# A change to a kernel

A Trainium2 kernel in Tile. Each change is traced through the code before it is run; then its result is given, and at the end why.

## The inputs

From the reference program:

~~~python
kernel_name = 'mk_pixart_seq_d1_seqx_r2_67aa4b'
~~~

The reference program's inputs, by name, type and shape:

~~~text
x: float32 [16, 1024, 512]
ctx_1024: float32 [16, 64, 512]
cond_1024: float32 [16, 512]
L0_xcond_Wq: float32 [512, 512]
L0_xcond_bq: float32 [512]
L0_xcond_Wkv: float32 [512, 1024]
L0_xcond_bkv: float32 [1024]
L0_xcond_Wp: float32 [512, 512]
L0_xcond_bp: float32 [512]
L0_xcond_Wss_q: float32 [512, 1024]
L0_xcond_bss_q: float32 [1024]
L0_xcond_Wss_kv: float32 [512, 1024]
L0_xcond_bss_kv: float32 [1024]
~~~

## The kernel

This version passes the check below.

~~~python
import math
from contextlib import ExitStack
import concourse.bass as bass
import concourse.tile as tile
from concourse import mybir
from concourse._compat import with_exitstack
from concourse.masks import make_identity
F32 = mybir.dt.float32
AF = mybir.ActivationFunctionType
ALU = mybir.AluOpType
AX = mybir.AxisListType
PSUM = bass.MemoryType.PSUM
P = 128
EPS = 1e-5
@with_exitstack
def cross_attention_block(
    ctx: ExitStack,
    tc: tile.TileContext,
    x: bass.AP,
    context: bass.AP,
    cond: bass.AP,
    w_q: bass.AP,
    b_q: bass.AP,
    w_kv: bass.AP,
    b_kv: bass.AP,
    w_p: bass.AP,
    b_p: bass.AP,
    w_ss_q: bass.AP,
    b_ss_q: bass.AP,
    w_ss_kv: bass.AP,
    b_ss_kv: bass.AP,
    out: bass.AP,
):
    nc = tc.nc
    B, LQ, H = x.shape
    LKV = context.shape[1]
    NH = 16
    DH = H // NH
    NC = H // P
    HPC = P // DH
    TB = 512
    NT = TB // P
    BPB = LQ // TB
    NB = B * BPB
    NJ = TB // 32
    HK = LKV // 2
    SCALE = 1.0 / math.sqrt(DH)
    assert H == 512 and 2 * LKV == P and BPB == 2 and NC == 4 and HPC == 4 and B == 16
    const = ctx.enter_context(tc.tile_pool(name="const", bufs=1))
    xpool = ctx.enter_context(tc.tile_pool(name="xpool", bufs=2))
    hpool = ctx.enter_context(tc.tile_pool(name="hpool", bufs=1))
    qpool = ctx.enter_context(tc.tile_pool(name="qpool", bufs=2))
    big = ctx.enter_context(tc.tile_pool(name="big", bufs=1))
    rpool = ctx.enter_context(tc.tile_pool(name="rpool", bufs=1))
    opool = ctx.enter_context(tc.tile_pool(name="opool", bufs=1))
    kvpool = ctx.enter_context(tc.tile_pool(name="kvpool", bufs=1))
    dram = ctx.enter_context(tc.tile_pool(name="dram", bufs=2, space=bass.MemoryType.DRAM))
    small = ctx.enter_context(tc.tile_pool(name="small", bufs=3))
    ps_s = ctx.enter_context(tc.tile_pool(name="ps_s", bufs=2, space=PSUM))
    ps_m = ctx.enter_context(tc.tile_pool(name="ps_m", bufs=1, space=PSUM))
    ctx.enter_context(tc.manual_schedule())
    nc.scalar.preload_act_table_set("natural_log_exp_and_others")
    ring = [0, 1, 2, 3]
    def bank(name, k=None):
        if k is None:
            k = ring.pop(0)
            ring.append(k)
        return ps_m.tile([P, TB], F32, tag=f"mm{k}", name=name)
    early = opool.tile([P, NC, TB], F32, tag="ot", name="early").rearrange("p c n -> p (c n)")
    room = [0]
    def early_tile(p, n):
        room[0] += n
        return early[:p, room[0] - n : room[0]]
    c_sb = early_tile(B, H)
    nc.sync.dma_start(c_sb, cond)
    ctx_tiles, x_tiles, r_tiles = {}, {}, {}
    def load_context(b):
        t = kvpool.tile([P, H], F32, tag="ctx", name=f"ctx_{b}")
        nc.sync.dma_start(t, context[b : b + 2].rearrange("b k h -> (b k) h"))
        ctx_tiles[b] = t
    def rows_of(a, i):
        b, s = divmod(i, BPB)
        return a[b, s * TB : (s + 1) * TB, :].rearrange("(t p) h -> p t h", p=P)
    def load_x(i):
        t = xpool.tile([P, NT, H], F32, tag="x", name=f"x_{i}")
        nc.sync.dma_start(t, rows_of(x, i))
        x_tiles[i] = t
    def load_residual(i):
        tag = "r" if i < NB - 1 else "x"
        r = xpool.tile([P, NT, H], F32, tag=tag, name=f"r_{i}")
        nc.sync.dma_start(r, rows_of(x, i))
        r_tiles[i] = r
    w_ss = {}
    def load_scale_shift(name, w):
        for j in range(2):
            t = big.tile([P, NC, H], F32, tag=f"big{len(w_ss)}", name=f"wss_{name}_{j}")
            nc.sync.dma_start(t, w[:, j * H : (j + 1) * H].rearrange("(c p) o -> p c o", p=P))
            w_ss[name, j] = t
    load_x(0)
    NBR = 6 * NC
    brow = early_tile(NBR, P)
    at = 0
    for src, n in ((b_ss_q, 2 * NC), (b_ss_kv, 2 * NC), (b_q, NC), (b_kv[0:H], NC)):
        nc.sync.dma_start(brow[at : at + n, :], src.rearrange("(r f) -> r f", f=P))
        at += n
    load_scale_shift("q", w_ss_q)
    w_q_sb = const.tile([P, NC, H], F32, name="w_q_sb")
    nc.sync.dma_start(w_q_sb, w_q.rearrange("(c p) o -> p c o", p=P))
    load_context(0)
    load_x(1)
    load_scale_shift("kv", w_ss_kv)
    w_kv_sb = const.tile([P, NC, 2 * H], F32, name="w_kv_sb")
    nc.sync.dma_start(w_kv_sb, w_kv.rearrange("(c p) o -> p c o", p=P))
    b_v_sb = const.tile([P, P], F32, name="b_v_sb")
    for c in range(NC):
        nc.sync.dma_start(
            b_v_sb[c * 32 : (c + 1) * 32, :],
            b_kv[H + c * P : H + (c + 1) * P].rearrange("(o h) -> o h", o=1).to_broadcast([32, P]),
        )
    b_p_sb = const.tile([P, H], F32, name="b_p_sb")
    w_p_sb = const.tile([P, NC, H], F32, name="w_p_sb")
    def load_projection_bias():
        nc.sync.dma_start(b_p_sb, b_p.rearrange("(o h) -> o h", o=1).to_broadcast([P, H]))
    def load_projection():
        nc.sync.dma_start(w_p_sb, w_p.rearrange("(c p) o -> p c o", p=P))
    ident = const.tile([P, P], F32, name="ident")
    make_identity(nc, ident)
    eps_sb = const.tile([P, 1], F32, name="eps_sb")
    nc.vector.memset(eps_sb, EPS)
    ln_half = const.tile([P, 1], F32, name="ln_half")
    nc.vector.memset(ln_half, -math.log(2.0))
    BW = 32
    silu_t = early_tile(P, NC * BW).rearrange("p (c b) -> p c b", c=NC)
    nc.vector.memset(silu_t, 0.0)
    pc = bank("pc")
    for c in range(NC):
        nc.tensor.transpose(
            pc[:, c * B : (c + 1) * B], c_sb[:, c * P : (c + 1) * P], ident[:B, :B]
        )
    pcv = pc[:, : NC * B].rearrange("p (c b) -> p c b", c=NC)
    den = early_tile(P, NC * B).rearrange("p (c b) -> p c b", c=NC)
    nc.scalar.activation(den, pcv, AF.Exp, scale=-1.0)
    nc.vector.tensor_scalar_add(den, den, 1.0)
    nc.vector.reciprocal(den, den)
    nc.vector.tensor_tensor(silu_t[:, :, :B], pcv, den, ALU.mult)
    bias_t = const.tile([P, NBR], F32, name="bias_t")
    bq_t = bias_t[:, 4 * NC : 5 * NC]
    bk_t = bias_t[:, 5 * NC : 6 * NC]
    def biases():
        pb = bank("pb")
        nc.tensor.transpose(pb[:, :NBR], brow, ident[:NBR, :NBR])
        nc.vector.tensor_copy(bias_t, pb[:, :NBR])
    ss, ssr = {}, {}
    def scale_shift_rows(name, h):
        pss = bank(f"pss_{name}_{h}")
        for c in range(NC):
            for p in range(NC):
                nc.tensor.matmul(
                    pss[32 * p : 32 * p + 32, :P],
                    lhsT=silu_t[:, c, :],
                    rhs=w_ss[name, h][:, c, p * P : (p + 1) * P],
                    start=(c == 0),
                    stop=(c == NC - 1),
                )
        ssr[name, h] = early_tile(P, P)
        nc.vector.tensor_copy(ssr[name, h], pss[:, :P])
    def scale_shift(name, off, h):
        pst = bank(f"pst_{name}_{h}")
        nc.tensor.transpose(pst[:, :P], ssr.pop((name, h)), ident)
        if h == 0:
            ss[name] = const.tile([P, 2 * NC, BW], F32, name=f"ss_{name}")
        at = h * NC
        t = ss[name][:, at : at + NC, :]
        nc.vector.tensor_tensor(
            t,
            pst[:, :P].rearrange("f (p b) -> f p b", p=NC),
            bias_t[:, off + at : off + at + NC].unsqueeze(2).to_broadcast([P, NC, BW]),
            ALU.add,
        )
        if h == 0:
            nc.vector.tensor_scalar_add(t, t, 1.0)
    def row_stats(mv, r):
        bs = small.tile([P, 6], F32, tag="bs", name="bs")
        nc.vector.bn_stats(bs, r)
        nc.vector.bn_aggr(mv, bs)
    def rstd_of(mv, n, tag, apart):
        most = NT + 1 if tag == "q" else 1
        rstd = small.tile([P, 2, most], F32, tag=f"rstd{tag}", name=f"rstd{tag}")
        work = small.tile([P, 4, most], F32, tag=f"work{tag}", name=f"work{tag}")
        whole, rstd, work = rstd, rstd[:, :, :n], work[:, :, :n]
        half, w, ve, minus = (work[:, k, :] for k in range(4))
        mean, var = mv[:, :, 0], mv[:, :, 1]
        nc.scalar.activation(half, var, AF.Ln, bias=eps_sb)
        nc.scalar.activation(half, half, AF.Exp, scale=-0.5, bias=ln_half)
        if apart:
            nc.scalar.activation(w, half, AF.Square, scale=2.0)
            nc.scalar.activation(ve, var, AF.Identity, bias=eps_sb)
            nc.scalar.mul(minus, mean, -1.0)
            nc.gpsimd.tensor_tensor(w, ve, w, ALU.mult)
            nc.gpsimd.tensor_scalar(w, w, -1.0, 3.0, ALU.mult, ALU.add)
            nc.gpsimd.tensor_tensor(rstd[:, 0, :], w, half, ALU.mult)
            nc.gpsimd.tensor_tensor(rstd[:, 1, :], rstd[:, 0, :], minus, ALU.mult)
        else:
            tt = nc.vector.scalar_tensor_tensor
            tt(w, half, -4.0, half, ALU.mult, ALU.mult)
            tt(w, var, EPS, w, ALU.add, ALU.mult)
            tt(rstd[:, 0, :], w, 3.0, half, ALU.add, ALU.mult)
            tt(rstd[:, 1, :], rstd[:, 0, :], -1.0, mean, ALU.mult, ALU.mult)
        return whole
    q_mv, q_rstd, kv_rstd = {}, {}, {}
    def q_stats(i, ts=range(NT), kvb=None):
        if ts[0] == 0:
            q_mv[i] = small.tile([P, NT + 1, 2], F32, tag="mvq", name=f"mvq_{i}")
        for t in ts:
            row_stats(q_mv[i][:, t, :], x_tiles[i][:, t, :])
        if kvb is not None:
            row_stats(q_mv[i][:, NT, :], ctx_tiles[kvb])
    def q_scale(i, kvb=None):
        n = NT if kvb is None else NT + 1
        q_rstd[i] = rstd_of(q_mv.pop(i)[:, :n, :], n, "q", i > 1)
        if kvb is not None:
            kv_rstd[kvb] = (q_rstd[i], NT)
    kv_mv = {}
    def kv_stats(b):
        kv_mv[b] = small.tile([P, 1, 2], F32, tag="mvk", name=f"mvk_{b}")
        row_stats(kv_mv[b][:, 0, :], ctx_tiles[b])
    def kv_scale(b):
        kv_rstd[b] = (rstd_of(kv_mv.pop(b), 1, "k", b > 0), 0)
    def normalise(dst, src, rstd, j):
        nc.scalar.activation(
            dst, src, AF.Identity, bias=rstd[:, 1, j : j + 1], scale=rstd[:, 0, j : j + 1]
        )
    def hidden(i, ts):
        for t in ts:
            normalise(x_tiles[i][:, t, :], x_tiles[i][:, t, :], q_rstd[i], t)
    def residual(i, ts=range(NT)):
        for t in ts:
            nc.gpsimd.tensor_add(r_tiles[i][:, t, :], r_tiles[i][:, t, :], b_p_sb)
    k_tiles, v_tiles, xk_tiles, hk_tiles = {}, {}, {}, {}
    def context_hidden(b):
        hk = kvpool.tile([P, H], F32, tag="hk", name=f"hk_{b}")
        normalise(hk, ctx_tiles.pop(b), *kv_rstd.pop(b))
        hk_tiles[b] = hk
    def spare(name):
        return ps_s.tile([P, 2, TB], F32, tag="s", name=name)[:, 0, :]
    def context_turned(b, pt):
        hk = hk_tiles.pop(b)
        for c in range(NC):
            nc.tensor.transpose(pt[:, c * P : (c + 1) * P], hk[:, c * P : (c + 1) * P], ident)
        xk_tiles[b] = kvpool.tile([P, NC, P], F32, tag="xk", name=f"xk_{b}")
    pkt_tiles = {}
    def context_scaled(b):
        pkt_tiles[b] = spare(f"pkt_{b}")
        context_turned(b, pkt_tiles[b])
    def by_batch(t):
        return t.rearrange("p c (j k) -> p c j k", j=2)
    def of_batches(b, at):
        t = ss["kv"][:, at : at + NC, b : b + 2]
        return t.unsqueeze(3).to_broadcast([P, NC, 2, LKV])
    def context_scale(b):
        pt = pkt_tiles.pop(b).rearrange("p (c k) -> p c k", c=NC)
        nc.vector.tensor_tensor(by_batch(xk_tiles[b]), by_batch(pt), of_batches(b, 0), ALU.mult)
    def context_shift(b):
        xk = by_batch(xk_tiles[b])
        nc.gpsimd.tensor_tensor(xk, xk, of_batches(b, NC), ALU.add)
    def context_features(b):
        pt = bank(f"pkt_{b}")
        context_turned(b, pt)
        xk = xk_tiles[b]
        sk = ss["kv"]
        for c in range(NC):
            for j in range(2):
                at = c * P + j * LKV
                nc.scalar.activation(
                    xk[:, c, j * LKV : (j + 1) * LKV],
                    pt[:, at : at + LKV],
                    AF.Identity,
                    scale=sk[:, c, b + j : b + j + 1],
                    bias=sk[:, NC + c, b + j : b + j + 1],
                )
    pk_tiles = {}
    def key_products(b, pk):
        xk = xk_tiles[b]
        pk_tiles[b] = pk
        for o in range(NC):
            for c in range(NC):
                nc.tensor.matmul(
                    pk[:, o * P : (o + 1) * P],
                    lhsT=w_kv_sb[:, c, o * P : (o + 1) * P],
                    rhs=xk[:, c, :],
                    start=(c == 0),
                    stop=(c == NC - 1),
                )
    def key_tiles(b):
        pk = pk_tiles.pop(b)
        kt = kvpool.tile([P, NC, P], F32, tag="kt", name=f"kt_{b}", bufs=2)
        nc.vector.tensor_tensor(
            kt,
            pk.rearrange("p (c k) -> p c k", c=NC),
            bk_t.unsqueeze(2).to_broadcast([P, NC, P]),
            ALU.add,
        )
        for j in range(2):
            k_tiles[b + j] = kt[:, :, j * LKV : (j + 1) * LKV]
    pv_tiles = {}
    def keys(b):
        key_products(b, bank(f"pk_{b}"))
        key_tiles(b)
    def value_products(b, pv=None):
        xk = xk_tiles.pop(b)
        pv = bank(f"pv_{b}") if pv is None else pv
        pv = pv.rearrange("p (j z f) -> p j z f", j=2, z=2)
        for j in range(2):
            for z in range(2):
                at = j * LKV + z * HK
                for k in range(NC):
                    for c in range(NC):
                        nc.tensor.matmul(
                            pv[c * 32 : (c + 1) * 32, j, z, :],
                            lhsT=xk[:, k, at : at + HK],
                            rhs=w_kv_sb[:, k, H + c * P : H + (c + 1) * P],
                            start=(k == 0),
                            stop=(k == NC - 1),
                        )
        pv_tiles[b] = pv
    def value_tiles(b):
        pv = pv_tiles.pop(b)
        for j in range(2):
            vt = kvpool.tile([P, 2, P], F32, tag="vt", name=f"vt_{b + j}", bufs=4)
            nc.vector.tensor_tensor(
                vt, pv[:, j], b_v_sb.unsqueeze(1).to_broadcast([P, 2, P]), ALU.add
            )
            v_tiles[b + j] = vt
    xt_tiles, qt_tiles, wq_tiles, ht_tiles = {}, {}, {}, {}
    bqs = const.tile([P, NC, BW], F32, name="bqs")
    bqs_rows = early_tile(P, P)
    def query_bias_rows():
        pbq = bank("pbq")
        for c in range(NC):
            for o in range(NC):
                nc.tensor.matmul(
                    pbq[32 * o : 32 * o + 32, :P],
                    lhsT=ss["q"][:, NC + c, :],
                    rhs=w_q_sb[:, c, o * P : (o + 1) * P],
                    start=(c == 0),
                    stop=(c == NC - 1),
                )
        nc.vector.tensor_copy(bqs_rows, pbq[:, :P])
    def query_bias():
        pbt = bank("pbt")
        nc.tensor.transpose(pbt[:, :P], bqs_rows, ident)
        nc.vector.tensor_tensor(
            bqs,
            pbt[:, :P].rearrange("p (o b) -> p o b", o=NC),
            bq_t.unsqueeze(2).to_broadcast([P, NC, BW]),
            ALU.add,
        )
    def query_weights(b):
        t = qpool.tile([P, NC, H], F32, tag="wq", name=f"wq_{b}")
        for c in range(NC):
            scale = ss["q"][:, c, b : b + 1]
            if b == 0 and c % 2:
                nc.vector.tensor_scalar_mul(t[:, c, :], w_q_sb[:, c, :], scale)
            else:
                nc.scalar.mul(t[:, c, :], w_q_sb[:, c, :], scale)
        wq_tiles[b] = t
    def turn(i, ts):
        if ts[0] == 0:
            ht_tiles[i] = hpool.tile([P, 4, NC, NT, 32], F32, tag="ht", name=f"ht_{i}")
        for t in ts:
            nc.vector.transpose(
                ht_tiles[i][:, :, :, t, :].rearrange("p k c b -> p c k b"),
                x_tiles[i][:, t, :].rearrange("p (c k b) -> p c k b", c=NC, k=4),
            )
        if ts[-1] == NT - 1:
            x_tiles.pop(i)
    def move(i):
        ht = ht_tiles.pop(i)
        xt = qpool.tile([P, 4, NC, NT * 32], F32, tag="xt", name=f"xt_{i}")
        for k in range(4):
            for g in range(4):
                (nc.scalar if i == 1 and k > 1 else nc.sync).dma_start(
                    xt[32 * k : 32 * k + 32, g],
                    ht[32 * g : 32 * g + 32, k].rearrange("p c t b -> p c (t b)"),
                )
        xt_tiles[i] = xt
    def first_features(ts):
        if 0 in ts:
            xt_tiles[0] = qpool.tile([P, 4, NC, P], F32, tag="xt", name="xt_0")
        for t in ts:
            pt = bank(f"pxt_{t}")
            for c in range(NC):
                nc.tensor.transpose(
                    pt[:, c * P : (c + 1) * P], x_tiles[0][:, t, c * P : (c + 1) * P], ident
                )
            dst = xt_tiles[0][:, t].rearrange("p c n -> p (c n)")
            if t % 2:
                nc.vector.tensor_copy(dst, pt)
            else:
                nc.scalar.copy(dst, pt)
        if ts[-1] == NT - 1:
            x_tiles.pop(0)
    pq_tiles = {}
    def queries(i, o, later=False):
        xt, b = xt_tiles[i], i // BPB
        w = wq_tiles.get(b, w_q_sb)
        if o == 0:
            tag = "vb" if i in (1, 3) else "qt"
            qt_tiles[i] = qpool.tile([P, NC, TB], F32, tag=tag, name=f"qt_{i}", bufs=1)
        pq = bank(f"pq_{i}_{o}")
        for c in range(NC):
            nc.tensor.matmul(
                pq.rearrange("p (g n) -> p g n", g=4),
                lhsT=w[:, c, o * P : (o + 1) * P],
                rhs=xt[:, :, c, :],
                start=(c == 0),
                stop=(c == NC - 1),
            )
        pq_tiles[i, o] = pq
        if not later:
            queried(i, o)
    def queried(i, o):
        pq, b = pq_tiles.pop((i, o)), i // BPB
        dst = qt_tiles[i][:, o, :]
        if i > 0:
            dst = dst.rearrange("p (t g b) -> p g t b", t=NT, g=4)
            pq = pq.rearrange("p (g t b) -> p g t b", g=4, t=NT)
        bias = bqs[:, o, b : b + 1] if b in wq_tiles else bq_t[:, o : o + 1]
        nc.scalar.activation(dst, pq, AF.Identity, bias=bias)
    def scale_features(i, cs=range(NC)):
        xt, b = xt_tiles[i], i // BPB
        for c in cs:
            nc.scalar.activation(
                xt[:, :, c, :],
                xt[:, :, c, :],
                AF.Identity,
                scale=ss["q"][:, c, b : b + 1],
                bias=ss["q"][:, NC + c, b : b + 1],
            )
    HO, HT, HC = H // 2, TB // 2, NC // 2
    sums_of = {}
    def query_half(m, k):
        return w_q_sb[:, k * HC : (k + 1) * HC, m * HO : (m + 1) * HO]
    def query_weight_sums():
        t = qpool.tile([P, 4, HC, HO], F32, tag="wq", name="wq_sums")
        sums_of["wq"] = t
        tt = nc.gpsimd.tensor_tensor
        tt(t[:, 0], query_half(1, 0), query_half(1, 1), ALU.add)
        tt(t[:, 1], t[:, 0], query_half(0, 0), ALU.subtract)
        tt(t[:, 2], query_half(0, 0), query_half(1, 0), ALU.subtract)
        tt(t[:, 3], query_half(0, 1), t[:, 1], ALU.subtract)
    def feature_half(i, k, n):
        return xt_tiles[i][:, 2 * n : 2 * n + 2, k * HC : (k + 1) * HC, :]
    def feature_sums(i):
        if "xt" not in sums_of:
            sums_of["xt"] = qpool.tile([P, 4, 2, HC, P], F32, tag="wq", name="xt_sums")
        t = sums_of["xt"]
        tt = nc.gpsimd.tensor_tensor
        b12 = feature_half(i, 0, 1)
        tt(t[:, 0], feature_half(i, 1, 1), b12, ALU.subtract)
        tt(b12, b12, feature_half(i, 0, 0), ALU.subtract)
        tt(t[:, 1], feature_half(i, 1, 1), b12, ALU.subtract)
        tt(t[:, 2], feature_half(i, 1, 0), t[:, 1], ALU.subtract)
    qa = {}
    def query_product(i, n):
        w, t = sums_of["wq"], sums_of["xt"]
        a, x = {
            1: (query_half(0, 0), feature_half(i, 0, 0)),
            2: (query_half(0, 1), feature_half(i, 1, 0)),
            3: (w[:, 3], feature_half(i, 1, 1)),
            4: (query_half(1, 1), t[:, 2]),
            5: (w[:, 0], feature_half(i, 0, 1)),
            6: (w[:, 1], t[:, 1]),
            7: (w[:, 2], t[:, 0]),
        }[n]
        k = 0 if n in (1, 6, 5, 3) else 1
        new = n in (1, 7)
        if new:
            qa[k] = bank(f"pq_{i}_{n}", k)
        for m in range(2):
            for c in range(HC):
                nc.tensor.matmul(
                    qa[k][:, m * HT : (m + 1) * HT].rearrange("p (g n) -> p g n", g=2),
                    lhsT=a[:, c, m * P : (m + 1) * P],
                    rhs=x[:, :, c, :],
                    start=new and m == 0 and c == 0,
                    stop=c == HC - 1,
                    skip_group_check=True,
                )
    def query_seed(i):
        qa[1] = bank(f"pq_{i}_2", 1)
        nc.scalar.copy(qa[1], qa[0])
    def query_places(i, n, k, m):
        pq = qa[k][:, m % 2 * HT : (m % 2 + 1) * HT]
        dst = qt_tiles[i][:, m, :].rearrange("p (t g b) -> p g t b", t=NT, g=4)
        return (
            pq.rearrange("p (g t b) -> p g t b", g=2, t=NT),
            dst[:, 2 * n : 2 * n + 2],
        )
    def query_out(i, n):
        k, m, h = {2: (1, 0, 0), 6: (0, 1, 0), 7: (1, 1, 1), 3: (0, 0, 1)}[n]
        if n == 2:
            qt_tiles[i] = qpool.tile([P, NC, TB], F32, tag="qt", name=f"qt_{i}", bufs=1)
        for o in (2 * m, 2 * m + 1):
            src, dst = query_places(i, h, k, o)
            nc.scalar.activation(dst, src, AF.Identity, bias=bq_t[:, o : o + 1])
    def query_added(i, n):
        k, h = {5: (0, 1), 4: (1, 0)}[n]
        for o in (2, 3):
            src, dst = query_places(i, h, k, o)
            nc.vector.tensor_tensor(dst, src, dst, ALU.add)
    s_tiles, m_tiles = {}, {}
    def scores(i, z, crossed=False):
        kt, qt = k_tiles[i // BPB], qt_tiles[i]
        pss = [ps_s.tile([P, 2, TB], F32, tag="s", name=f"ps_{i}_{z}_{e}") for e in range(2)]
        for r in range(HPC):
            rows = slice(32 * r, 32 * r + 32)
            for c in range(NC):
                nc.tensor.matmul(
                    pss[r // 2][32 * c : 32 * c + 32, r % 2, :],
                    lhsT=kt[rows, c, z * HK : (z + 1) * HK],
                    rhs=qt[rows, c, :],
                    start=True,
                    stop=True,
                )
        if z == 0:
            m_tiles[i] = small.tile([P, 2, HPC, NJ], F32, tag="m2", name=f"m2_{i}")
        s_sb = big.tile([P, HPC, TB], F32, tag=f"big{i % 2 * 2 + z}", name=f"s_{i}_{z}")
        def maximum(e):
            nc.vector.tensor_reduce(
                m_tiles[i][:, z, 2 * e : 2 * e + 2, :],
                pss[e].rearrange("p r (j a) -> p r j a", a=32),
                AX.X,
                ALU.max,
                apply_transpose=True,
            )
        def copied(e):
            nc.scalar.copy(s_sb[:, 2 * e : 2 * e + 2, :], pss[e])
        for step in (
            ((maximum, 0), (copied, 1), (maximum, 1), (copied, 0))
            if crossed
            else ((maximum, 0), (copied, 0), (maximum, 1), (copied, 1))
        ):
            step[0](step[1])
        s_tiles[i, z] = s_sb
    def both(dst, src, op):
        nc.vector.tensor_reduce(dst, src.rearrange("p z r j -> p (r j) z"), AX.X, op)
    def spread(i, src, name, other=False):
        if other:
            t = qpool.tile([P, 4, NC, NT * 32], F32, tag="xt", name=name)
            t = t.rearrange("p g c n -> p (g c n)")
        else:
            t = rpool.tile([P, HPC * TB], F32, tag="spread", name=name)
        nc.vector.transpose(t, src.unsqueeze(2).to_broadcast([P, HPC * NJ, 32]))
        return t.rearrange("p (r q) -> p r q", r=HPC)
    mb_tiles = {}
    def maxima(i):
        m = small.tile([P, HPC * NJ], F32, tag="m", name=f"m_{i}")
        both(m, m_tiles.pop(i), ALU.max)
        mb_tiles[i] = spread(i, m, f"mb_{i}", other=i == NB - 1)
    def subtract(i, eng=nc.gpsimd, zs=(0, 1)):
        for z in zs:
            eng.tensor_tensor(s_tiles[i, z], s_tiles[i, z], mb_tiles[i], ALU.subtract)
    l_tiles = {}
    def weights(i, z):
        p = s_tiles[i, z]
        nc.scalar.activation(p, p, AF.Exp, scale=SCALE)
    def sums(i, z):
        if z == 0:
            l_tiles[i] = small.tile([P, 2, HPC, NJ], F32, tag="l2", name=f"l2_{i}")
        nc.vector.tensor_reduce(
            l_tiles[i][:, z],
            s_tiles[i, z].rearrange("p r (j a) -> p r j a", a=32),
            AX.X,
            ALU.add,
            apply_transpose=True,
        )
    vb_tiles = {}
    def inverse(i):
        v = small.tile([P, HPC * NJ], F32, tag="v", name=f"v_{i}")
        both(v, l_tiles.pop(i), ALU.add)
        nc.vector.reciprocal(v, v)
        vb_tiles[i] = spread(i, v, f"vb_{i}", other=i in (1, NB - 1))
    def divide(i, eng=nc.gpsimd):
        vb = vb_tiles.pop(i)
        for z in range(2):
            eng.tensor_tensor(s_tiles[i, z], s_tiles[i, z], vb, ALU.mult)
    sum_tiles, lt_tiles, vt_rows = {}, {}, {}
    def total(i):
        t = big.tile([P, HPC, TB], F32, tag=f"big{(i + 1) % 2 * 2}", name=f"sum_{i}")
        nc.gpsimd.tensor_tensor(t, s_tiles[i, 0], s_tiles[i, 1], ALU.add)
        sum_tiles[i] = t
    def row_total(i):
        lt_tiles[i] = small.tile([P, HPC, NJ], F32, tag="lt", name=f"lt_{i}")
        nc.vector.tensor_reduce(
            lt_tiles[i],
            sum_tiles.pop(i).rearrange("p r (j a) -> p r j a", a=32),
            AX.X,
            ALU.add,
            apply_transpose=True,
        )
    def inverse_rows(i):
        lt = lt_tiles.pop(i)
        nc.vector.reciprocal(lt, lt)
        v = small.tile([P, NC, NJ], F32, tag="vr", name=f"vr_{i}")
        d = dram.tile([NC, 32, HPC, NJ], F32, tag="lt", name=f"ltd_{i}")
        nc.sync.dma_start(d.rearrange("c a r j -> (c a) r j"), lt)
        for r in range(HPC):
            nc.sync.dma_start(v[32 * r : 32 * r + 32], d[:, :, r, :].rearrange("c a j -> a c j"))
        vt_rows[i] = v
    def spread_rows(i):
        v = vt_rows.pop(i).rearrange("p c j -> p (c j)")
        t = qpool.tile([P, NC, TB], F32, tag="vb", name=f"vb_{i}", bufs=1)
        nc.vector.transpose(
            t.rearrange("p c q -> p (c q)"), v.unsqueeze(2).to_broadcast([P, NC * NJ, 32])
        )
        vb_tiles[i] = t
    def divided(i):
        vb = vb_tiles.pop(i)
        ot_tiles[i] = opool.tile([P, NC, TB], F32, tag="ot", name=f"ot_{i}")
        for e in range(2):
            cs = slice(2 * e, 2 * e + 2)
            nc.vector.tensor_tensor(ot_tiles[i][:, cs, :], po_tiles[i][e], vb[:, cs, :], ALU.mult)
    po_tiles, ot_tiles = {}, {}
    def mix(i, apart=True):
        vt = v_tiles[i // BPB]
        if apart:
            pairs = [ps_s.tile([P, 2, TB], F32, tag="s", name=f"po_{i}_{e}") for e in range(2)]
            po = [pairs[c // 2][:, c % 2, :] for c in range(NC)]
            po_tiles[i] = pairs
        else:
            po = [bank(f"po_{i}_{c}") for c in range(NC)]
            po_tiles[i] = po
        for z in range(2):
            p = s_tiles.pop((i, z))
            for c in range(NC):
                rows = slice(32 * c, 32 * c + 32)
                for r in range(HPC):
                    nc.tensor.matmul(
                        po[c][32 * r : 32 * r + 32, :],
                        lhsT=vt[rows, z, 32 * r : 32 * r + 32],
                        rhs=p[rows, r, :],
                        start=(z == 0),
                        stop=(z == 1),
                    )
    def mixed(i, es=(0, 1)):
        if es[0] == 0:
            if i == NB - 2:
                ot = hpool.tile([P, 4, NC, NT, 32], F32, tag="ht", name=f"ot_{i}")
                ot_tiles[i] = ot.rearrange("p k c t b -> p k (c t b)")
            else:
                ot_tiles[i] = opool.tile([P, NC, TB], F32, tag="ot", name=f"ot_{i}")
        n = NC // len(po_tiles[i])
        for e in es:
            for c in range(2 * e, 2 * e + 2, n):
                dst = ot_tiles[i][:, c : c + n, :] if n > 1 else ot_tiles[i][:, c, :]
                nc.scalar.copy(dst, po_tiles[i][c // n])
    pp_tiles = {}
    def project(i, t, later=False):
        pp = bank(f"pp_{i}_{t}")
        for c in range(NC):
            nc.tensor.matmul(
                pp,
                lhsT=ot_tiles[i][:, c, t * P : (t + 1) * P],
                rhs=w_p_sb[:, c, :],
                start=(c == 0),
                stop=(c == NC - 1),
            )
        pp_tiles[i, t] = pp
        if not later:
            projected(i, t)
    def projected(i, t):
        r = r_tiles[i]
        nc.vector.tensor_add(r[:, t, :], pp_tiles.pop((i, t)), r[:, t, :])
        nc.sync.dma_start(rows_of(out, i)[:, t, :], r[:, t, :])
        if t == NT - 1:
            r_tiles.pop(i)
    WT = const.tile([P, 4, HC, HO], F32, name="WT")
    def half_weights(k, o):
        return w_p_sb[:, k * HC : (k + 1) * HC, o * HO : (o + 1) * HO]
    def weight_sums():
        tt = nc.gpsimd.tensor_tensor
        tt(WT[:, 0], half_weights(0, 1), half_weights(1, 1), ALU.add)
        tt(WT[:, 1], WT[:, 0], half_weights(0, 0), ALU.subtract)
        tt(WT[:, 2], half_weights(0, 0), half_weights(0, 1), ALU.subtract)
        tt(WT[:, 3], half_weights(1, 0), WT[:, 1], ALU.subtract)
        tt(b_diff, b_second, b_first, ALU.subtract)
    b_first, b_second = b_p_sb[:, :HO], b_p_sb[:, HO:]
    b_diff = const.tile([P, HO], F32, name="b_diff")
    acc = {}
    def biased(i, k):
        acc[k] = bank(f"pp_{i}_{k}", k)
        b = b_first if k == 2 else b_diff
        b = b.unsqueeze(1).to_broadcast([P, 2, HO])
        nc.scalar.copy(acc[k].rearrange("p (t h) -> p t h", t=2), b)
    s1_tiles, s2_tiles = {}, {}
    def half_rows(i, m, k):
        return ot_tiles[i][:, k * HC : (k + 1) * HC, m * HT : (m + 1) * HT]
    def row_sums(i, n):
        tt = nc.gpsimd.tensor_tensor
        if n == 0:
            s1_tiles[i] = opool.tile([P, HC, HT], F32, tag="s1", name=f"s1_{i}")
            tt(s1_tiles[i], half_rows(i, 1, 0), half_rows(i, 0, 0), ALU.subtract)
            tt(half_rows(i, 1, 0), half_rows(i, 1, 1), half_rows(i, 1, 0), ALU.subtract)
        else:
            s2_tiles[i] = opool.tile([P, HC, HT], F32, tag="s2", name=f"s2_{i}")
            tt(s2_tiles[i], half_rows(i, 1, 1), s1_tiles[i], ALU.subtract)
            tt(half_rows(i, 0, 1), half_rows(i, 0, 1), s2_tiles[i], ALU.subtract)
    def product(i, n):
        rows, cols = {
            1: (lambda: half_rows(i, 0, 0), half_weights(0, 0)),
            2: (lambda: half_rows(i, 0, 1), half_weights(1, 0)),
            3: (lambda: half_rows(i, 1, 1), WT[:, 3]),
            4: (lambda: half_rows(i, 0, 1), half_weights(1, 1)),
            5: (lambda: s1_tiles.pop(i), WT[:, 0]),
            6: (lambda: s2_tiles.pop(i), WT[:, 1]),
            7: (lambda: half_rows(i, 1, 0), WT[:, 2]),
        }[n]
        rows = rows()
        k = 2 if n in (1, 6, 5, 3) else 3
        if n == 2:
            acc[k] = bank(f"pp_{i}_{n}", k)
        for t in range(2):
            for c in range(HC):
                nc.tensor.matmul(
                    acc[k][:, t * HO : (t + 1) * HO],
                    lhsT=rows[:, c, t * P : (t + 1) * P],
                    rhs=cols[:, c, :],
                    start=n == 2 and t == 0 and c == 0,
                    stop=c == HC - 1,
                    skip_group_check=True,
                )
    def added(i, n):
        m, o = {1: (0, 0), 2: (0, 0), 6: (0, 1), 7: (1, 1), 5: (1, 1), 4: (0, 1), 3: (1, 0)}[n]
        r = r_tiles[i][:, 2 * m : 2 * m + 2, o * HO : (o + 1) * HO]
        k = 2 if n in (1, 6, 5, 3) else 3
        nc.vector.tensor_add(r, acc[k].rearrange("p (t h) -> p t h", t=2), r)
        if n in (3, 4):
            nc.sync.dma_start(
                rows_of(out, i)[:, 2 * m : 2 * m + 2, :], r_tiles[i][:, 2 * m : 2 * m + 2, :]
            )
        if n == 3:
            r_tiles.pop(i)
    q_stats(0)
    q_scale(0)
    hidden(0, range(NT))
    biases()
    scale_shift_rows("q", 0)
    first_features((0, 1))
    scale_shift("q", 0, 0)
    scale_shift_rows("q", 1)
    first_features((2,))
    scale_shift("q", 0, 1)
    first_features((3,))
    query_weights(0)
    query_bias_rows()
    kv_stats(0)
    kv_scale(0)
    queries(0, 0, later=True)
    context_hidden(0)
    query_bias()
    queried(0, 0)
    q_stats(1)
    q_scale(1)
    hidden(1, (0, 1))
    queries(0, 1)
    hidden(1, (2, 3))
    load_x(2)
    load_residual(0)
    load_projection_bias()
    for h in range(2):
        scale_shift_rows("kv", h)
    turn(1, range(NT))
    move(1)
    load_projection()
    load_x(3)
    queries(0, 2)
    for h in range(2):
        scale_shift("kv", 2 * NC, h)
    context_features(0)
    q_stats(2)
    q_scale(2)
    queries(0, 3)
    keys(0)
    hidden(2, range(NT))
    scores(0, 0)
    turn(2, range(NT))
    move(2)
    load_context(2)
    load_x(4)
    load_residual(1)
    residual(0)
    value_products(0)
    scores(0, 1)
    maxima(0)
    subtract(0, nc.vector, (0,))
    value_tiles(0)
    subtract(0, nc.vector, (1,))
    queries(1, 0)
    query_weights(1)
    queries(1, 1)
    weights(0, 0)
    queries(1, 2)
    weights(0, 1)
    sums(0, 0)
    queries(1, 3)
    query_weight_sums()
    sums(0, 1)
    inverse(0)
    divide(0)
    scores(1, 0)
    queries(2, 0)
    q_stats(3)
    queries(2, 1)
    q_scale(3)
    scores(1, 1)
    maxima(1)
    subtract(1)
    queries(2, 2)
    hidden(3, (0, 1))
    mix(0, apart=False)
    mixed(0)
    hidden(3, (2, 3))
    queries(2, 3)
    turn(3, range(NT))
    move(3)
    kv_stats(2)
    q_stats(4)
    project(0, 0)
    weights(1, 0)
    sums(1, 0)
    project(0, 1)
    weights(1, 1)
    residual(1)
    load_x(5)
    q_scale(4)
    kv_scale(2)
    scores(2, 0)
    sums(1, 1)
    inverse(1)
    divide(1)
    project(0, 2)
    context_hidden(2)
    hidden(4, (0, 1))
    scores(2, 1)
    maxima(2)
    subtract(2)
    weight_sums()
    hidden(4, (2, 3))
    project(0, 3)
    queries(3, 0)
    queries(3, 1)
    queries(3, 2)
    turn(4, range(NT))
    load_residual(2)
    move(4)
    mix(1)
    mixed(1)
    q_stats(5)
    weights(2, 0)
    queries(3, 3)
    project(1, 0)
    sums(2, 0)
    weights(2, 1)
    project(1, 1)
    sums(2, 1)
    inverse(2)
    divide(2)
    q_scale(5)
    context_features(2)
    scale_features(4)
    project(1, 2)
    load_x(6)
    scores(3, 0, crossed=True)
    project(1, 3)
    ring[:] = [0, 1]
    scores(3, 1)
    maxima(3)
    subtract(3)
    queries(4, 0)
    load_residual(3)
    hidden(5, (0, 1))
    biased(2, 2)
    mix(2)
    mixed(2)
    hidden(5, (2, 3))
    q_stats(6)
    turn(5, range(NT))
    move(5)
    q_scale(6)
    row_sums(2, 0)
    load_x(7)
    queries(4, 1)
    product(2, 1)
    added(2, 1)
    product(2, 2)
    weights(3, 0)
    added(2, 2)
    biased(2, 3)
    weights(3, 1)
    total(3)
    queries(4, 2)
    keys(2)
    hidden(6, range(NT))
    scale_features(5)
    row_sums(2, 1)
    turn(6, range(NT))
    load_x(8)
    product(2, 7)
    q_stats(7)
    value_products(2)
    value_tiles(2)
    row_total(3)
    inverse_rows(3)
    queries(4, 3)
    feature_sums(5)
    move(6)
    q_scale(7)
    for i in range(4, NB - 2):
        a, b, n, f = i - 1, i - 2, i + 1, i + 2
        kvb = i // 4 * 2 + 2
        kv = i % 4 if kvb < B else None
        if kv == 0:
            load_context(kvb)
        scores(i, 0, crossed=True)
        product(b, 6)
        added(b, 6)
        query_product(n, 1)
        query_seed(n)
        added(b, 7)
        scores(i, 1)
        product(b, 5)
        added(b, 5)
        maxima(i)
        subtract(i)
        product(b, 4)
        if i + 3 < NB:
            hidden(i + 3, (0, 1, 2))
        query_product(n, 2)
        query_out(n, 2)
        product(b, 3)
        spread_rows(a)
        if i + 3 < NB:
            hidden(i + 3, (3,))
        added(b, 4)
        added(b, 3)
        biased(a, 2)
        load_residual(i)
        mix(a)
        divided(a)
        row_sums(a, 0)
        query_product(n, 6)
        weights(i, 0)
        query_out(n, 6)
        if kv == 1:
            context_hidden(kvb)
        scale_features(f, (0, 1))
        product(a, 1)
        if i + 4 < NB:
            q_stats(i + 4, (0,))
        added(a, 1)
        product(a, 2)
        if i + 4 < NB:
            q_stats(i + 4, (1,))
        added(a, 2)
        weights(i, 1)
        total(i)
        query_product(n, 7)
        query_out(n, 7)
        biased(a, 3)
        scale_features(f, (2, 3))
        row_sums(a, 1)
        if kv == 1:
            context_scaled(kvb)
        if kv == 2:
            key_products(kvb, spare(f"pk_{kvb}"))
        if kv == 3:
            value_products(kvb, spare(f"pv_{kvb}"))
        if i + 3 < NB:
            turn(i + 3, range(NT))
        if i + 5 < NB:
            load_x(i + 5)
        elif i == NB - 3:
            load_residual(NB - 1)
        query_product(n, 5)
        query_added(n, 5)
        if i + 4 < NB:
            q_stats(i + 4, (2,))
        if kv == 1:
            context_scale(kvb)
        if kv == 2:
            key_tiles(kvb)
        if kv == 3:
            value_tiles(kvb)
        query_product(n, 4)
        query_added(n, 4)
        if i + 4 < NB:
            q_stats(i + 4, (3,), kvb=kvb if kv == 0 else None)
        query_product(n, 3)
        query_out(n, 3)
        if f < NB - 1:
            feature_sums(f)
        else:
            residual(i)
        product(a, 7)
        row_total(i)
        inverse_rows(i)
        if i + 3 < NB:
            move(i + 3)
        if i + 4 < NB:
            q_scale(i + 4, kvb=kvb if kv == 0 else None)
        if kv == 1:
            context_shift(kvb)
    y, z = NB - 2, NB - 1
    residual(z)
    scores(y, 0, crossed=True)
    product(y - 2, 6)
    added(y - 2, 6)
    added(y - 2, 7)
    scores(y, 1)
    product(y - 2, 5)
    added(y - 2, 5)
    maxima(y)
    subtract(y, nc.vector)
    queries(z, 0)
    product(y - 2, 4)
    product(y - 2, 3)
    spread_rows(y - 1)
    added(y - 2, 4)
    added(y - 2, 3)
    ring[:] = [1, 2, 3, 0]
    load_residual(y)
    mix(y - 1)
    divided(y - 1)
    weights(y, 0)
    queries(z, 1)
    sums(y, 0)
    weights(y, 1)
    residual(y)
    queries(z, 2)
    sums(y, 1)
    queries(z, 3)
    inverse(y)
    divide(y)
    scores(z, 0)
    project(y - 1, 0)
    scores(z, 1)
    maxima(z)
    project(y - 1, 1)
    subtract(z, nc.vector)
    project(y - 1, 2, later=True)
    mix(y)
    weights(z, 0)
    mixed(y, (0,))
    weights(z, 1)
    mixed(y, (1,))
    sums(z, 0)
    projected(y - 1, 2)
    sums(z, 1)
    inverse(z)
    divide(z, nc.vector)
    project(y - 1, 3)
    project(y, 0)
    project(y, 1)
    project(y, 2)
    mix(z)
    mixed(z)
    project(y, 3)
    for t in range(NT):
        project(z, t)
_INS = [
    "x",
    "ctx_1024",
    "cond_1024",
    "L0_xcond_Wq",
    "L0_xcond_bq",
    "L0_xcond_Wkv",
    "L0_xcond_bkv",
    "L0_xcond_Wp",
    "L0_xcond_bp",
    "L0_xcond_Wss_q",
    "L0_xcond_bss_q",
    "L0_xcond_Wss_kv",
    "L0_xcond_bss_kv",
]
_OUTS = [((16, 1024, 512), "float32")]
def kernel(**inputs):
    import numpy as _np
    import concourse.bacc as _bacc
    import concourse.tile as _tile
    from concourse import mybir as _mybir
    from concourse.bass_utils import run_bass_kernel_spmd as _run
    nc = _bacc.Bacc("TRN2", target_bir_lowering=False, num_devices=1)
    arrays, args = {}, []
    for name in _INS:
        a = _np.ascontiguousarray(inputs[name])
        arrays[f"in_{name}_dram"] = a
        args.append(nc.dram_tensor(f"in_{name}_dram", a.shape, _mybir.dt.from_np(a.dtype), kind="ExternalInput").ap())
    for i, (shape, dtype) in enumerate(_OUTS):
        dt = _mybir.dt.from_np(_np.dtype(dtype))
        args.append(nc.dram_tensor(f"out_{i}_dram", shape, dt, kind="ExternalOutput").ap())
    with _tile.TileContext(nc) as tc:
        cross_attention_block(tc, *args)
    r = _run(nc, [arrays], core_ids=[0])
    return r.results[0]["out_0_dram"]
~~~

## The check

Each version is built for the chip and then run in the instruction-level simulator with its race detector on. The run must end, and the outputs must be finite and agree with the reference within bounds. A version can fail by a data race, a semaphore race, a deadlock, NaN or inf, wrong values, a read of memory that it has not written, or a refusal by the build. The simulator fills memory that was never written with NaN and refuses most reads of bytes that still belong to an earlier tile. Tile gives a tile its slot at its first write; tiles of one tag take their slots in the order in which the code first writes them, while other ready work may be reordered; a deadlock over slots is found when the kernel is built.

## Change 1, to the kernel above

~~~diff
--- before.py
+++ after.py
@@ -82,7 +82,7 @@
         b, s = divmod(i, BPB)
         return a[b, s * TB : (s + 1) * TB, :].rearrange("(t p) h -> p t h", p=P)
     def load_x(i):
-        t = xpool.tile([P, NT, H], F32, tag="x", name=f"x_{i}")
+        t = xpool.tile([P, NT, H], F32, tag="r" if i == 3 else "x", name=f"x_{i}")
         nc.sync.dma_start(t, rows_of(x, i))
         x_tiles[i] = t
     def load_residual(i):
@@ -112,11 +112,10 @@
     w_kv_sb = const.tile([P, NC, 2 * H], F32, name="w_kv_sb")
     nc.sync.dma_start(w_kv_sb, w_kv.rearrange("(c p) o -> p c o", p=P))
     b_v_sb = const.tile([P, P], F32, name="b_v_sb")
-    for c in range(NC):
-        nc.sync.dma_start(
-            b_v_sb[c * 32 : (c + 1) * 32, :],
-            b_kv[H + c * P : H + (c + 1) * P].rearrange("(o h) -> o h", o=1).to_broadcast([32, P]),
-        )
+    def load_value_bias():
+        for c in range(NC):
+            b = b_kv[H + c * P : H + (c + 1) * P].rearrange("(o h) -> o h", o=1)
+            nc.sync.dma_start(b_v_sb[c * 32 : (c + 1) * 32, :], b.to_broadcast([32, P]))
     b_p_sb = const.tile([P, H], F32, name="b_p_sb")
     w_p_sb = const.tile([P, NC, H], F32, name="w_p_sb")
     def load_projection_bias():
@@ -217,7 +216,7 @@
             row_stats(q_mv[i][:, NT, :], ctx_tiles[kvb])
     def q_scale(i, kvb=None):
         n = NT if kvb is None else NT + 1
-        q_rstd[i] = rstd_of(q_mv.pop(i)[:, :n, :], n, "q", i > 1)
+        q_rstd[i] = rstd_of(q_mv.pop(i)[:, :n, :], n, "q", i > 3)
         if kvb is not None:
             kv_rstd[kvb] = (q_rstd[i], NT)
     kv_mv = {}
@@ -366,7 +365,8 @@
         wq_tiles[b] = t
     def turn(i, ts):
         if ts[0] == 0:
-            ht_tiles[i] = hpool.tile([P, 4, NC, NT, 32], F32, tag="ht", name=f"ht_{i}")
+            pool, tag = (big, "big2") if i == 2 else (hpool, "ht")
+            ht_tiles[i] = pool.tile([P, 4, NC, NT, 32], F32, tag=tag, name=f"ht_{i}")
         for t in ts:
             nc.vector.transpose(
                 ht_tiles[i][:, :, :, t, :].rearrange("p k c b -> p c k b"),
@@ -379,7 +379,7 @@
         xt = qpool.tile([P, 4, NC, NT * 32], F32, tag="xt", name=f"xt_{i}")
         for k in range(4):
             for g in range(4):
-                (nc.scalar if i == 1 and k > 1 else nc.sync).dma_start(
+                (nc.gpsimd if i < 4 and k % 2 else nc.sync).dma_start(
                     xt[32 * k : 32 * k + 32, g],
                     ht[32 * g : 32 * g + 32, k].rearrange("p c t b -> p c (t b)"),
                 )
@@ -404,9 +404,6 @@
     def queries(i, o, later=False):
         xt, b = xt_tiles[i], i // BPB
         w = wq_tiles.get(b, w_q_sb)
-        if o == 0:
-            tag = "vb" if i in (1, 3) else "qt"
-            qt_tiles[i] = qpool.tile([P, NC, TB], F32, tag=tag, name=f"qt_{i}", bufs=1)
         pq = bank(f"pq_{i}_{o}")
         for c in range(NC):
             nc.tensor.matmul(
@@ -421,6 +418,9 @@
             queried(i, o)
     def queried(i, o):
         pq, b = pq_tiles.pop((i, o)), i // BPB
+        if o == 0:
+            tag = "vb" if i == 1 else "qt"
+            qt_tiles[i] = qpool.tile([P, NC, TB], F32, tag=tag, name=f"qt_{i}", bufs=1)
         dst = qt_tiles[i][:, o, :]
         if i > 0:
             dst = dst.rearrange("p (t g b) -> p g t b", t=NT, g=4)
@@ -580,7 +580,7 @@
         v = small.tile([P, HPC * NJ], F32, tag="v", name=f"v_{i}")
         both(v, l_tiles.pop(i), ALU.add)
         nc.vector.reciprocal(v, v)
-        vb_tiles[i] = spread(i, v, f"vb_{i}", other=i in (1, NB - 1))
+        vb_tiles[i] = spread(i, v, f"vb_{i}", other=i == NB - 1)
     def divide(i, eng=nc.gpsimd):
         vb = vb_tiles.pop(i)
         for z in range(2):
@@ -599,6 +599,9 @@
             ALU.add,
             apply_transpose=True,
         )
+    def halves_total(i):
+        lt_tiles[i] = small.tile([P, HPC, NJ], F32, tag="lt", name=f"lt_{i}")
+        both(lt_tiles[i].rearrange("p r j -> p (r j)"), l_tiles.pop(i), ALU.add)
     def inverse_rows(i):
         lt = lt_tiles.pop(i)
         nc.vector.reciprocal(lt, lt)
@@ -754,6 +757,9 @@
     first_features((3,))
     query_weights(0)
     query_bias_rows()
+    load_x(2)
+    load_value_bias()
+    load_x(3)
     kv_stats(0)
     kv_scale(0)
     queries(0, 0, later=True)
@@ -765,15 +771,12 @@
     hidden(1, (0, 1))
     queries(0, 1)
     hidden(1, (2, 3))
-    load_x(2)
-    load_residual(0)
-    load_projection_bias()
     for h in range(2):
         scale_shift_rows("kv", h)
     turn(1, range(NT))
     move(1)
     load_projection()
-    load_x(3)
+    load_projection_bias()
     queries(0, 2)
     for h in range(2):
         scale_shift("kv", 2 * NC, h)
@@ -781,139 +784,180 @@
     q_stats(2)
     q_scale(2)
     queries(0, 3)
-    keys(0)
+    key_products(0, bank("pk_0"))
     hidden(2, range(NT))
-    scores(0, 0)
-    turn(2, range(NT))
+    q_stats(3)
+    turn(2, (0,))
+    key_tiles(0)
+    turn(2, (1, 2, 3))
     move(2)
+    load_x(4)
+    load_residual(0)
     load_context(2)
-    load_x(4)
-    load_residual(1)
-    residual(0)
+    q_scale(3)
+    hidden(3, range(NT))
     value_products(0)
+    value_tiles(0)
+    scores(0, 0, crossed=True)
+    queries(1, 0)
+    turn(3, (0, 1))
     scores(0, 1)
     maxima(0)
-    subtract(0, nc.vector, (0,))
-    value_tiles(0)
-    subtract(0, nc.vector, (1,))
-    queries(1, 0)
+    turn(3, (2, 3))
+    subtract(0, nc.vector)
+    queries(1, 1)
     query_weights(1)
-    queries(1, 1)
+    weight_sums()
+    queries(1, 2)
     weights(0, 0)
-    queries(1, 2)
+    queries(1, 3)
+    move(3)
+    load_x(5)
+    load_residual(1)
     weights(0, 1)
+    query_weight_sums()
+    ring[:] = [0, 1]
     sums(0, 0)
-    queries(1, 3)
-    query_weight_sums()
+    scores(1, 0, crossed=True)
     sums(0, 1)
-    inverse(0)
-    divide(0)
-    scores(1, 0)
+    halves_total(0)
+    inverse_rows(0)
     queries(2, 0)
-    q_stats(3)
-    queries(2, 1)
-    q_scale(3)
     scores(1, 1)
     maxima(1)
     subtract(1)
+    queries(2, 1)
     queries(2, 2)
-    hidden(3, (0, 1))
-    mix(0, apart=False)
-    mixed(0)
-    hidden(3, (2, 3))
+    biased(0, 2)
+    mix(0)
+    spread_rows(0)
+    divided(0)
+    weights(1, 0)
     queries(2, 3)
-    turn(3, range(NT))
-    move(3)
-    kv_stats(2)
-    q_stats(4)
-    project(0, 0)
-    weights(1, 0)
+    weights(1, 1)
+    row_sums(0, 0)
+    q_stats(4, kvb=2)
+    q_scale(4, kvb=2)
+    row_sums(0, 1)
+    product(0, 1)
+    added(0, 1)
     sums(1, 0)
-    project(0, 1)
-    weights(1, 1)
-    residual(1)
-    load_x(5)
-    q_scale(4)
-    kv_scale(2)
-    scores(2, 0)
+    product(0, 2)
+    added(0, 2)
+    scores(2, 0, crossed=True)
+    biased(0, 3)
+    hidden(4, (0, 1))
+    queries(3, 0, later=True)
     sums(1, 1)
-    inverse(1)
-    divide(1)
-    project(0, 2)
-    context_hidden(2)
-    hidden(4, (0, 1))
+    halves_total(1)
+    inverse_rows(1)
     scores(2, 1)
+    queried(3, 0)
+    hidden(4, (2, 3))
     maxima(2)
     subtract(2)
-    weight_sums()
-    hidden(4, (2, 3))
-    project(0, 3)
-    queries(3, 0)
+    product(0, 7)
     queries(3, 1)
+    turn(4, range(NT))
+    move(4)
+    load_x(6)
+    added(0, 7)
+    mix(1)
+    product(0, 6)
+    added(0, 6)
+    spread_rows(1)
+    divided(1)
+    context_hidden(2)
     queries(3, 2)
-    turn(4, range(NT))
+    weights(2, 0)
+    product(0, 5)
+    added(0, 5)
+    q_stats(5)
+    product(0, 4)
+    added(0, 4)
+    product(0, 3)
+    added(0, 3)
     load_residual(2)
-    move(4)
-    mix(1)
-    mixed(1)
-    q_stats(5)
-    weights(2, 0)
+    biased(1, 2)
+    row_sums(1, 0)
     queries(3, 3)
-    project(1, 0)
-    sums(2, 0)
     weights(2, 1)
-    project(1, 1)
-    sums(2, 1)
-    inverse(2)
-    divide(2)
+    total(2)
     q_scale(5)
+    row_sums(1, 1)
     context_features(2)
     scale_features(4)
-    project(1, 2)
-    load_x(6)
+    product(1, 1)
+    added(1, 1)
+    product(1, 2)
+    added(1, 2)
+    biased(1, 3)
+    feature_sums(4)
+    row_total(2)
+    inverse_rows(2)
     scores(3, 0, crossed=True)
-    project(1, 3)
-    ring[:] = [0, 1]
+    product(1, 7)
+    query_product(4, 1)
+    query_seed(4)
+    added(1, 7)
     scores(3, 1)
+    hidden(5, (0, 1, 2))
+    product(1, 6)
+    added(1, 6)
     maxima(3)
     subtract(3)
-    queries(4, 0)
+    query_product(4, 2)
+    query_out(4, 2)
+    product(1, 5)
+    added(1, 5)
+    product(1, 4)
+    product(1, 3)
+    hidden(5, (3,))
+    spread_rows(2)
+    added(1, 4)
+    added(1, 3)
+    biased(2, 2)
     load_residual(3)
-    hidden(5, (0, 1))
-    biased(2, 2)
     mix(2)
-    mixed(2)
-    hidden(5, (2, 3))
-    q_stats(6)
+    divided(2)
+    row_sums(2, 0)
     turn(5, range(NT))
     move(5)
-    q_scale(6)
-    row_sums(2, 0)
     load_x(7)
-    queries(4, 1)
+    query_product(4, 6)
+    weights(3, 0)
+    query_out(4, 6)
+    q_stats(6)
     product(2, 1)
     added(2, 1)
     product(2, 2)
-    weights(3, 0)
     added(2, 2)
-    biased(2, 3)
+    q_scale(6)
     weights(3, 1)
     total(3)
-    queries(4, 2)
-    keys(2)
+    query_product(4, 7)
+    query_out(4, 7)
+    biased(2, 3)
+    row_sums(2, 1)
+    key_products(2, spare("pk_2"))
     hidden(6, range(NT))
-    scale_features(5)
-    row_sums(2, 1)
+    query_product(4, 5)
+    query_added(4, 5)
+    key_tiles(2)
     turn(6, range(NT))
     load_x(8)
+    query_product(4, 4)
+    query_added(4, 4)
+    scale_features(5)
+    value_products(2, spare("pv_2"))
+    q_stats(7)
+    value_tiles(2)
+    query_product(4, 3)
+    query_out(4, 3)
+    feature_sums(5)
     product(2, 7)
-    q_stats(7)
-    value_products(2)
-    value_tiles(2)
     row_total(3)
     inverse_rows(3)
-    queries(4, 3)
-    feature_sums(5)
     move(6)
     q_scale(7)
     for i in range(4, NB - 2):
~~~

### Trace

1. The hunks, in diff order.
   - `load_x`: x_3 moves to tag "r".
   - `b_v_sb`: its loads become `load_value_bias()`.
   - `q_scale`: the GpSimd form applies only for i > 3.
   - `turn`: ht_2 goes to tag "big2".
   - `move`: for i < 4, odd k issues from GpSimd.
   - `queries`/`queried`: the qt tile is created in `queried`; only qt_1 uses "vb".
   - `inverse`: "xt" is used only for NB-1.
   - New `halves_total` fills "lt" from l2.
   - Prologue: loads move, and blocks 0 to 2 go through `product`/`added`, `inverse_rows`, `spread_rows`, `divided`; block 4 goes through `query_product`.

2. Tag "x" and "r", two slots each. "x": x_0, x_1, x_2, x_4, x_5, x_6. `load_x(2)` stands after `first_features((3,))`, x_0's last reader; x_4 needs x_1, whose `turn(1)` is earlier; x_5 needs x_2, after `turn(2)`; x_6 needs x_4, after `turn(4)`. "r": x_3, r_0, then r_1 takes x_3's slot after `turn(3, (2, 3))`; r_2 follows `added(0, 3)`, r_3 follows `added(1, 3)`. Every release precedes its taker in the code, so no slot cycle arises here.

3. Tag "big2": kv weights half 0, ht_2, s_1_0, sum_2, s_3_0. `scale_shift_rows("kv", 0)` precedes `turn(2, (0,))`. ht_2 holds 4*4*4*32 = 2048 floats, as does s with 4*512, so the slot does not grow. `move(2)` precedes `scores(1, 0)`. `total(2)` follows `mix(1)`, the last reader of s_1_0, and `row_total(2)` precedes `scores(3, 0)`. These close.

4. Does a "qt" or "vb" tile wait on a later release? qt_2 is first written in `queried(2, 0)`, after `scores(0, 1)`. vb_0 needs qt_1, whose last reader is `scores(1, 1)`, before `spread_rows(0)`. qt_3 is written by `queried(3, 0)`, placed after `scores(2, 1)`; the `later=True` exists for that. qt_4 appears in `query_out(4, 2)`, after `scores(3, 1)`. Closed.

5. "xt" and "wq". xt_2 follows `queries(0, 3)`, xt_3 follows `queries(1, 3)`, xt_4 follows `queries(2, 3)`, xt_5 follows `queries(3, 3)`, and xt_6 follows `query_product(4, 3)`. `query_weight_sums()` takes wq_0's slot after `queries(1, 3)`, and `feature_sums(4)` takes wq_1's after `queries(3, 3)`. Closed.

6. PSUM. After `ring[:] = [0, 1]` the ring leaves mm2 and mm3 to `biased` and `product`. mm2: `biased(1, 2)` follows `added(0, 3)`. mm3: `product(1, 2)` follows `added(0, 4)`, and `biased(1, 3)` follows `added(1, 2)`. The score slots are freed by `divided(0)` before `scores(2, 0)`, and by `divided(1)` and `divided(2)` later. Closed.

7. New operands. `move` on GpSimd is a plain SBUF copy; the Trainium skill's DMA page allows plain copies there. `load_value_bias()` precedes `value_tiles(0)`. `weight_sums()` comes after both projection loads and before `biased(0, 3)`, which needs b_diff. ctx_2 is loaded before `q_stats(4, kvb=2)`. `halves_total(0)` writes all 4*16 columns of lt before `inverse_rows(0)` reads it. No unwritten read is found.

8. Bias of blocks 0 and 1: `residual(0)` and `residual(1)` are gone. `biased(i, 2)` puts b_first in mm2 and `biased(i, 3)` puts b_diff in mm3, in the same places as for block 2. The bias is carried by the products, so this closes.

9. Does the seven-product chain keep its operand order? For n = 2 the table gives `2: (lambda: half_rows(i, 0, 1), half_weights(1, 0))`, and for n = 4 `4: (lambda: half_rows(i, 0, 1), half_weights(1, 1))`. Both name the same bytes: columns k = 2, 3 and rows 0 to 255 of ot. Between them stands `row_sums(i, 1)`, whose last line is `tt(half_rows(i, 0, 1), half_rows(i, 0, 1), s2_tiles[i], ALU.subtract)`, an in-place overwrite.

10. Write A11, A12, A21, A22 for the quarters of ot. `row_sums(i, 0)` gives s1 = A21 - A11 and turns A21 into A22 - A21. `row_sums(i, 1)` gives s2 = A22 - s1 and turns A12 into A12 - s2. In the passing code, block 2 runs `row_sums(2, 0)`, `product(2, 1)`, `product(2, 2)`, and only then `row_sums(2, 1)`; so product 2 is A12*B21 and product 4 is (A12 - s2)*B22. In the loop `row_sums(a, 1)` also comes after `product(a, 2)`.

11. Block 0 in the new code: `row_sums(0, 0)`, `q_stats(4, kvb=2)`, `q_scale(4, kvb=2)`, `row_sums(0, 1)`, `product(0, 1)`, `added(0, 1)`, `sums(1, 0)`, `product(0, 2)`. The overwrite is written before product 2, and the dependency on ot orders the matmul behind the GpSimd write. Product 2 therefore computes (A12 - s2)*B21. Could the lambda have captured older data? It only forms a view, and `divided(0)` is the only other writer of ot_0. Nothing restores A12.

12. Block 1 has the same order: `row_sums(1, 0)`, `queries(3, 3)`, `row_sums(1, 1)`, then `product(1, 1)` and `product(1, 2)`. Block 2 runs `product(2, 2)` before `row_sums(2, 1)` and is right. Product 1 reads A11, which neither sum alters.

13. Where the error lands: `added(i, 2)` adds mm3 to r[:, 0:2, 0:256]. For blocks 0 and 1, output rows 0 to 255 and columns 0 to 255 lack s2*B21, with s2 = A22 - A21 + A11. That is a term of the size of the projected attention itself, finite and ordered. mm3 is then replaced by `biased(i, 3)`, so the error stays in that quarter.

14. Weighing: slots, banks and operands close in steps 2 to 8, so the build and the run are expected to finish without a race. The certain fault, on every schedule, is the early `row_sums(0, 1)` and `row_sums(1, 1)`, which give product 2 the wrong operand. The forecast is finite but wrong values in a quarter of the first two blocks; only a loose bound would hide it.

Verdict before the run: it gives wrong values (chance of passing: 5 in 100).

### Result

The version deadlocked.

~~~text
DeadlockException: Deadlock detected!
Tile ot_1_1040 (needed by I-1041, InstTensorTensor from kernel.py::626) is waiting for a slot of tag 'ot' of pool 'opool' (bufs=1); all of that tag's slots are held by ot_0_830.
Tile pp_1_2_1084 (needed by I-1085, InstTensorCopy from kernel.py::698) is waiting for a slot of tag 'mm2' of pool 'ps_m' (bufs=1); all of that tag's slots are held by pp_0_2_792.
If the tiles on a line above must be live at the same time, raise bufs= for their tag or give some of them another tag.
  line 1146, in kernel: with _tile.TileContext(nc) as tc:
~~~

## Trying a fix

ot_1_1040, at I-1041, waits for the one "ot" slot, held by ot_0_830; pp_1_2_1084, at I-1085, waits for "mm2", held by pp_0_2_792. The change writes `divided(1)` after `added(0, 6)` but before `added(0, 5)`, both on VectorE. Releasing ot_0 needs `product(0, 4)` and `product(0, 3)`. Product 3 accumulates into mm2 and must follow `added(0, 5)`, which queues behind `divided(1)`: a cycle. `biased(1, 2)` waits behind it, since mm2 frees only after `added(0, 3)`. `divided(1)` must follow `added(0, 3)`, as `divided(a)` follows `added(b, 3)` in the loop; a second "ot" slot would cost SBUF. Separately, steps 9 to 12 found product 2 reading an overwritten operand; both second row sums must follow their product 2.

~~~diff
--- before.py
+++ after.py
@@ -839,5 +839,4 @@
     q_stats(4, kvb=2)
     q_scale(4, kvb=2)
-    row_sums(0, 1)
     product(0, 1)
     added(0, 1)
@@ -845,4 +844,5 @@
     product(0, 2)
     added(0, 2)
+    row_sums(0, 1)
     scores(2, 0, crossed=True)
     biased(0, 3)
@@ -867,5 +867,4 @@
     added(0, 6)
     spread_rows(1)
-    divided(1)
     context_hidden(2)
     queries(3, 2)
@@ -878,4 +877,5 @@
     product(0, 3)
     added(0, 3)
+    divided(1)
     load_residual(2)
     biased(1, 2)
@@ -885,5 +885,4 @@
     total(2)
     q_scale(5)
-    row_sums(1, 1)
     context_features(2)
     scale_features(4)
@@ -892,4 +891,5 @@
     product(1, 2)
     added(1, 2)
+    row_sums(1, 1)
     biased(1, 3)
     feature_sums(4)
~~~

All readers of ot_0 and `added(0, 5)` now precede `divided(1)`, so no release waits behind its taker. The po_1 pair holds both score slots longer, but their next taker is `scores(3, 0)`. Product 2 now reads the unmodified quarter, and s2_0 and s2_1 are still written before product 6. No tile is added. mm2 was last written in full by `queries(1, 3)`, so its written bits suit `biased(0, 2)`. The remaining risk is another queue cycle that the first one hid. Chance of passing: 84 in 100.

The patched version passed the check.

The run confirms that the patched version builds and agrees with the reference; it was not run on a chip. Both moves went in together, so neither is proven alone: the run does not show that the row sums needed moving, for which the case is the operand algebra of steps 9 to 12. The patch cures the slot cycle and keeps the change's plan. It gives up the earlier place of `divided(1)` in VectorE's queue: with one "ot" slot, `ot_1` could never be written while block 0's products still read `ot_0`. The sentence before the run that `divided(1)` must follow `added(0, 3)` was too strict. The cycle needs only that `divided(1)` stand after `added(0, 5)`, for which `product(0, 3)` waits; that placement was not run.

## Why change 1 failed

The deciding rule: with `bufs=1`, a tile's first write must not stand, on an in-order engine, ahead of work that the previous tile's last readers wait for. The one slot is the code's; the order of VectorE's queue is the one written under `tc.manual_schedule()`. Before the change, `mixed(1)` stood after `project(0, 3)`.

The second rule is that an in-place update must follow the last reader of the old value. The passing kernel kept `row_sums(2, 1)` after `product(2, 2)`.

On a chip. The build stops while the instructions are being ordered, so no program exists and nothing reaches a chip.

The trace in hindsight. No step visited tag "ot": steps 2 to 6 checked "x", "r", "big2", "qt", "vb", "xt", "wq" and the banks. Step 6 closed mm2 with "`biased(1, 2)` follows `added(0, 3)`", assuming that `added(0, 3)` can be reached, and step 14 inherited the gap. Step 6 also counted on `divided(1)` to free the score slots, though that is the very write that waits.

Listing the readers of ot_0 printed below `divided(1)` would have shown the reversed order, and following VectorE's queue would have closed the cycle.

The fault of steps 9 to 13 is sound by the code. It was never run alone, because the build stopped first. One clause of step 11 is false: `divided(0)` is not the only other writer of `ot_0`, since `row_sums(0, 0)` also overwrites a quarter of it. That is not the quarter that product 2 reads, so the step's conclusion stands.

To carry over. When a change interleaves two blocks that share a one-slot tag, place the new tile's first write against every reader of the old tile in code order. Where a reader comes later, follow what that reader waits for back to the queue of the engine that makes the write.
